# A change to a kernel

A Trainium2 kernel in raw Bass. Each change is traced through the code before it is run; then its result is given, and at the end why.

## The inputs

From the reference program:

~~~python
kernel_name = 'mk_xattn_ffn_d2_seqx_r8_412e62'
~~~

The reference program's inputs, by name, type and shape:

~~~text
x: float32 [8, 128, 256]
ctx_2048: float32 [8, 128, 256]
L0_xattn_encoding: float32 [2, 1, 1, 256, 8]
L0_xattn_Wq: float32 [128, 128]
L0_xattn_bq: float32 [128]
L0_xattn_Wk: float32 [128, 128]
L0_xattn_bk: float32 [128]
L0_xattn_Wv: float32 [128, 128]
L0_xattn_bv: float32 [128]
L0_xattn_Wm: float32 [128, 128]
L0_xattn_bm: float32 [128]
L0_ffn_router_weight: float32 [16, 256]
L0_ffn_e_bias: float32 [16]
L0_ffn_w_up: float32 [16, 256, 128]
L0_ffn_w_down: float32 [16, 128, 256]
L0_ffn_shared_up: float32 [256, 512]
L0_ffn_shared_down: float32 [512, 256]
L1_xattn_Wq: float32 [256, 256]
L1_xattn_Wk: float32 [256, 256]
L1_xattn_Wv: float32 [256, 256]
L1_ffn_W: float32 [256, 256]
L1_ffn_bias: float32 [256]
L1_ffn_rw1: float32 [64, 256]
L1_ffn_rb1: float32 [64]
L1_ffn_rw2: float32 [32, 64]
L1_ffn_rb2: float32 [32]
L1_ffn_A: float32 [16, 16, 256]
L1_ffn_B: float32 [16, 256, 16]
L1_ffn_gates: float32 [16]
~~~

## The kernel

This version passes the check below. Parts that the changes do not touch are left out, as marked.

~~~python
import itertools
import math
from contextlib import ExitStack
import numpy as np
import concourse.bass as bass
from concourse import mybir
F32 = mybir.dt.float32
BF16 = mybir.dt.bfloat16
I32 = mybir.dt.int32
ALU = mybir.AluOpType
ACT = mybir.ActivationFunctionType
AX_X = mybir.AxisListType.X
P = 128
NB = 8
# ... lines 15 to 18 left out
SCALE = HD ** -0.5
TERMS = 6
ROWS = 64
# ... lines 22 to 27 left out
INTER = 128
SHARED = 512
NCH = NE + SHARED // INTER
TOK = NB * P
HALF = TOK // 2
RH = 64
# ... lines 34 to 47 left out
    def then(self, ins):
        self.n += 1
        ins.then_inc(self.sem, 1)
        self.eng.wait_ge(self.sem, self.base + self.n)
# ... lines 52 to 56 left out
def build(nc, t, out):
    with ExitStack() as ctx:
# ... lines 59 to 111 left out
        before = sb("before", [P, P], BF16)
# ... lines 113 to 152 left out
        nrb1 = sb("nrb1", [2 * RH, 2])
        eh = sb("eh", [2 * RH, HALF // 2])
# ... lines 155 to 168 left out
        misc_free = sem("misc_free")
# ... lines 170 to 279 left out
        def tile_w(n, t_):
            at = 2 * (n % 2) + t_
            return f32_of(qstk[0])[:, at * D:(at + 1) * D]
# ... lines 283 to 291 left out
        def gather_buf(b, k):
            at = (2 * b + k) * D + (2 * b + k >= NB) * (NCH - NE) * INTER
            return wup.rearrange("p f e i -> p (f e i)")[:, at:at + D]
# ... lines 295 to 336 left out
                    A_AT[use_] = A_END
                    A_END += banks_of(use_)
        def first_use(start, uses, steps, flags, b):
            if isinstance(b, int):
                return start + sum(count(uses, steps, flags, x) for x in range(b))
            per = count(uses, steps, flags, 1)
            return start + count(uses, steps, flags, 0) - per + per * b
        CHUNK = NCH // 4
        FFN_IN = 16 * (2 * 4 + 2)
        B_EARLY = 6
        N_SHARED = NCH - NE
        SHARED_OF = ((0, 4), (4, 2), (6, 2))
        B_END = A_END
        C_PRO = [("v", 0), ("xT", 0), ("q", 0), ("xT", 1), ("q", 1), ("qT", 0), ("qT", 1)]
        C_GONE = [("v", 0), ("xT", 0), ("xT", 1), ("q", 0), ("qT", 0), ("q", 1), ("qT", 1)]
        C_BANK = {("v", 0): 4, ("xT", 0): 5, ("q", 0): 6, ("xT", 1): 0, ("q", 1): 1, ("qT", 0): 2, ("qT", 1): 2}
        def pro_bank(kind, b):
            return psum[:, C_BANK[kind, b], :]
        def pro_full(kind, b):
            return B_END + C_PRO.index((kind, b)) + 1
        def pro_gone(kind, b):
            return B_END + C_GONE.index((kind, b)) + 1
# ... lines 359 to 365 stand in the diff
                u += {1: [("xT", 2)], 3: [("q", 2)], 4: [("v", 1)], 6: [("qT", 2)]}.get(spot, [])
            u += [("qT", b + 2)] if spot == 3 and 0 < b < NB - 2 else []
            u += [("o", b - 1)] if spot == 4 and b else []
# ... lines 369 to 375 stand in the diff
        def bank_of(*use):
            return misc(C_FIRST + USES.index(use))
        def by_act(use):
            return use[0] in ("dxT", "wide", "v", "xT") and use != ("v", 1)
        def gone_v(*use):
            assert not by_act(use)
            return C_FIRST + len([x for x in USES[:USES.index(use) + 1] if not by_act(x)])
        def gone_a(*use):
            assert by_act(use)
            return len([x for x in USES[:USES.index(use) + 1] if by_act(x)])
        def wait_gone(engine, use):
            if by_act(use):
                engine.wait_ge(x_copied, gone_a(*use))
            else:
                engine.wait_ge(misc_free, gone_v(*use))
        def d_xn(b):
            return sq[:, (b % 2) * D:(b % 2 + 1) * D] if b % 4 >= 2 else xn[b % 2][:]
        N_RAW = 3
        def raw(b):
            return prob[2][:, b * 2 * D:(b + 1) * 2 * D] if b < 2 else f32_of(qstk[2])[:, 0:2 * D]
        def wide_bank(b):
            return bank_of("wide", 7) if b == 7 else psum[:, b - N_RAW, :]
# ... lines 398 to 406 stand in the diff
        def y_banks(c):
            return psum[:, 2:4, :] if c == 0 else psum[:, 7:8, :]
        def shared_rows(c):
            first, n = SHARED_OF[c]
            return slice(first * P, (first + n) * P)
        def shared_width(c):
            return SHARED_OF[c][1] * P
        def stack_rows(par, ten, half):
            return scr[par, ten].rearrange("(k r) n -> r k n", r=P)[:, 4 * half:4 * half + 4, :]
        def parts_count(b):
            return 96 * (b // SETS + 1) + 16 * (b % SETS == 0)
        def ones_of(eng, par):
            halves = vt[par][:].rearrange("m a (g t j) r -> m (a g) t j r", g=2, t=2)
            eng.memset(halves[:, :, 0, :, 24:25], 1.0)
            eng.memset(halves[:, :, 1, :, 17:18], 1.0).then_inc(pv_free, 1)
        def add_factors(eng):
            eng.tensor_tensor(qk[:], rope_ab[:, 0], rope_ab[:, 1], ALU.add).then_inc(qk_ready, 1)
        def take_rest(eng, par):
            eng.tensor_tensor(qk_rest[:], qk[:], parts[par][:, :, 0, :], ALU.subtract).then_inc(rest_done, 1)
        def take_third(eng, par, tens=slice(0, 2)):
            eng.tensor_tensor(parts[par][:, tens, 2, :], qk_rest[:, tens, :], parts[par][:, tens, 1, :], ALU.subtract
                              ).then_inc(lo_done, 1)
        block = ctx.enter_context(nc.Block())
        @block.sync
        def _(sp):
# ... lines 432 to 481 left out
            def max_rows(b, half, ready):
                sp.wait_ge(misc_free, ready)
# ... lines 484 to 512 left out
            for dst, name in ((wc[:], "wc"), (wd[:], "wd"), (wb[:], "wb"), (w1[:], "w1"), (w2[:], "w2"),
                              (nrb1[:, 0:1], "rb1")):
# ... lines 515 to 580 left out
        def _(pe):
# ... lines 582 to 592 left out
            def max_scores(par, pair, banks):
                for nb in range(2):
                    for s in range(2):
                        rows = slice(ROWS * s, ROWS * s + ROWS)
# ... lines 597 to 606 left out
            def scores(b, k, first=False):
# ... lines 608 to 611 left out
                for mb in range(2):
                    for s in range(2):
                        rows = slice(ROWS * s, ROWS * s + ROWS)
# ... lines 615 to 633 left out
            def turn_x(b):
                pe.wait_ge(xn_ready, NB + b + 1)
                if b < 2:
                    pe.wait_ge(misc_free, A_END)
# ... lines 638 to 646 left out
            for use in PROLOGUE[1:]:
                kind, b = use[0:2]
                u = PRO_AT[use]
                if u + banks_of(use) > 3:
                    pe.wait_ge(misc_free, u - 3 + banks_of(use))
# ... lines 652 to 668 left out
            def a_use(use, bank, u):
                kind, b = use[0:2]
                pe.wait_ge(misc_free, u - 3 + banks_of(use))
# ... lines 672 to 802 left out
            project_keys(3)
            up(0, 0)
            up(0, 1)
            experts = []
            for n in range(2 * N_SHARED):
                down(n // N_SHARED, n % N_SHARED)
                if n + 2 < 2 * N_SHARED:
                    up((n + 2) // N_SHARED, (n + 2) % N_SHARED)
                if n in (3, 4):
                    pe.wait_ge(owner_ready, 1)
                    experts.extend(counted(mybir.EngineType.PE, 16 * (n - 3), min(16 * (n - 2), TILES)))
            def products_wide(b, bank):
                pe.wait_ge(x_copied, gone_a("dxT", b))
                for f in range(2):
                    last = nc.tensor.matmul(bank, xnT[:, f, b * P:(b + 1) * P], wd[:, f, :], start=(f == 0), stop=(f == 1))
                return last
            def d_use(kind, n, bank):
                if kind == "dxT":
                    pe.wait_ge(xn_ready, 3 * NB + n + 1)
                    transposes([d_xn(n)[:, f * P:(f + 1) * P] for f in range(2)], bank)
                elif kind == "wide":
                    products_wide(n, bank).then_inc(misc_full, 1)
# ... lines 825 to 837 stand in the diff
                    last.then_inc(misc_full, 1)
            def wait_bank(use):
                i = USES.index(use)
                if i < 2:
                    pe.wait_ge(misc_free, C_FIRST + i - 1)
                else:
                    wait_gone(pe, USES[i - 2])
            def c_use(kind, b, bank):
                if kind == "xT":
                    pe.wait_ge(xn_ready, 2 * NB + b + 1)
                    transposes([xn[b % 2][:, f * P:(f + 1) * P] for f in range(2)], bank)
                elif kind == "q":
                    if b < 2:
                        pe.wait_ge(misc_free, pro_gone("xT", b))
                    else:
                        wait_gone(pe, ("xT", b))
                    for f in range(2):
                        last = nc.tensor.matmul(bank[:, 0:D], xT1[:, f, :], wc[:, f, 0:D], start=(f == 0), stop=(f == 1))
                    last.then_inc(misc_full, 1)
                elif kind == "qT":
                    transposes([qkn[:, 0, f * P:(f + 1) * P] for f in range(2)], bank)
                elif kind == "v":
# ... lines 860 to 866 left out
            def scores_c(b, k):
# ... lines 868 to 874 left out
                if b == 0 and k < 2:
                    pe.wait_ge(stacked_a, k + 1)
                    pe.wait_ge(misc_free, pro_gone("q", 1) if k == 0 else pro_gone("qT", 1))
                if b == 0 and k % 2:
                    pe.wait_ge(stacked_v, k // 2 + 1)
                for pp in range(2):
                    for ch in range(2):
                        for s in range(2):
                            at, rows = 2 * pp + ch, slice(ROWS * s, ROWS * s + ROWS)
                            last = nc.tensor.matmul(exp_buf(k)[:, s, at * P:(at + 1) * P],
# ... lines 885 to 888 left out
            def pv_c(b, par, k):
# ... lines 890 to 893 left out
                for pp in range(2):
                    for j in range(4):
                        h = 4 * pp + j
                        at = 4 * (j % 2) + 2 * pp + j // 2
                        g = 2 * (k % 2) + pp
                        last = nc.tensor.matmul(pv_bank(k // 2)[32 * j:32 * j + 32, g * P:(g + 1) * P],
                                                v[:, 8 * k + h, 8:40], prob[k % 2][:, at * P:(at + 1) * P],
# ... lines 901 to 952 left out
            def place_queries(part, made):
                pe.wait_ge(made, NB + 1)
                for g, kp in itertools.product(range(4), range(2)):
                    rows = slice(32 * g, 32 * g + 32)
# ... lines 957 to 970 left out
            pe.wait_ge(misc_free, pro_gone("q", 0))
# ... lines 972 to 978 left out
            pe.wait_ge(misc_free, pro_gone("q", 1))
# ... lines 980 to 982 left out
            def ring(*use):
                wait_bank(use)
                (d_use if use[0] in ("dxT", "wide", "dh", "dlg") else c_use)(*use, bank_of(*use))
            for b in range(NB):
                for spot in range(2 * C_STEPS):
                    step = spot // 2
                    if spot % 2:
                        pv_c(b, b % 2, step)
                    elif step < C_STEPS - 1:
                        scores_c(b, step + 1)
                    elif b + 1 < NB:
                        scores_c(b + 1, 0)
                    for use in c_uses(b, spot):
                        ring(*use)
            def wide(b):
                products_wide(b, wide_bank(b)).then_inc(wide_done, 1)
            def flip_wxa(b):
                if b >= 2:
                    pe.wait_ge(wt_done, b - 1)
                    pe.wait_ge(result, min(b - 1, N_RAW))
                pe.wait_ge(wxa_done, b + 1)
                for f in range(2):
                    last = nc.tensor.transpose(psum[:, 6 + b % 2, f * P:(f + 1) * P], wxa[b % 4][:, f * P:(f + 1) * P],
                                               eye[:])
                last.then_inc(wt_full, 1)
            def delta(b):
                pe.wait_ge(wt_done, b + 1)
                for f in range(2):
# ... lines 1011 to 1038 stand in the diff
                    flip_wxa(b + 1)
                delta(b)
        @block.scalar
        def _(act):
            def exps(b, k):
                act.wait_ge(st_full, b * PAIRS + k + 1)
                nc.scalar.activation(prob[(b * PAIRS + k) % 3][:], exp_buf(k).rearrange("p a n -> p (a n)"), ACT.Exp,
                                     scale=SCALE).then_inc(exp_done, 1)
            def first_parts(b):
                act.wait_ge(qk_ready, b + 2)
                if b >= 2:
                    act.wait_ge(parts_out[(b - 2) % SETS], parts_count(b - 2))
                nc.scalar.copy(parts[b % 2][:, :, 0, :], qk[:]).then_inc(hi_done, 1)
            def second_parts(b):
                act.wait_ge(rest_done, b + 1)
                nc.scalar.copy(parts[b % 2][:, :, 1, :], qk_rest[:]).then_inc(mid_done, 1)
            def take_values(b):
                u = A_AT["v+wm", b - 1]
                act.wait_ge(misc_full, u + 1)
                if b >= 2:
                    act.wait_ge(pv_done, QUADS * (b - 1))
                nc.scalar.copy(vt[b % 2][:, :, :, 8:16], misc(u)[:, 0:D].rearrange("m (a h d) -> m a h d", a=2, d=HD)
                               ).then_inc(v_taken, 1)
# ... lines 1062 to 1068 left out
            def up_weights(first):
                e = slice(first, first + CHUNK)
                act.dma_start(wup[:, :, e, :], t["wup"][:, :, e, :]).then_inc(ffn_in, 16)
            def down_weights(first):
                e = slice(first, first + CHUNK)
# ... lines 1074 to 1111 left out
            nc.scalar.activation(sc[:], sc[:], ACT.Exp, scale=-1.0).then_inc(sig_ready, 1)
# ... lines 1113 to 1145 left out
            for n in range(TILE_PAIRS):
                if n + 1 < TILE_PAIRS:
                    take_weights(n + 1)
                wide = len(tiles_of(n)) * P
                act.wait_ge(u_full, n + 1)
                nc.scalar.activation(rel[n % 2][:, 0:wide], psum[:, n % 2, 0:wide], ACT.Relu).then_inc(r_done, 1)
                act.wait_ge(r_done, n + 1)
                nc.scalar.activation(act2[n % 2][:, 0:wide], rel[n % 2][:, 0:wide], ACT.Square).then_inc(s_done, 1)
# ... lines 1154 to 1165 left out
            def guess_roots(b):
                act.wait_ge(ss_ready, b + 1)
                nc.scalar.activation(log_s[:], ss[b % 2][:], ACT.Ln, bias=eps_v[:, b:b + 1], scale=1.0
                                     ).then_inc(log_done, 1)
                act.wait_ge(log_done, 2 * b + 1)
                nc.scalar.activation(guess[b % 2][:, 0, :], log_s[:], ACT.Exp, bias=lead[:], scale=-0.5
# ... lines 1172 to 1181 left out
            def second_parts_c(gone, par):
                act.wait_ge(misc_free, gone)
                nc.scalar.copy(parts[par][:, 0, 1, :], qk_rest[:, 0, :]).then_inc(mid_done, 1)
            def take_xT_c(b):
                act.wait_ge(misc_full, full("xT", b))
                nc.scalar.copy(xT1[:], bank_of("xT", b)[:, 0:D].rearrange("p (f n) -> p f n", f=2)).then_inc(x_copied, 1)
            def take_v_c(b):
                act.wait_ge(misc_full, full("v", b))
                act.wait_ge(pv_done, NB * QUADS + (b - 1) * C_STEPS)
                nc.scalar.copy(vt[b % 2][:].rearrange("m a h r -> m (a h) r")[:, :, 8:16],
                               bank_of("v", b)[:, 0:D].rearrange("m (h d) -> m h d", d=HD)).then_inc(x_copied, 1)
            def stack_placed(g):
                act.wait_ge(placed, g + 1)
                nc.scalar.copy(qstk[0][:, 2 * g:2 * g + 2, :].rearrange("p k n -> p (k n)"), psum[:, 4 + g, :]
                               ).then_inc(stacked_a, 1)
            def pro_split(b):
                act.wait_ge(parts_out[b], parts_count(NB - 2 + b))
                first_parts_c(pro_full("qT", b), pro_bank("qT", b), b, None)
                second_parts_c(pro_gone("qT", b), b)
            squares(0, pro_full("q", 0), pro_bank("q", 0))
            guess_roots(0)
            squares(1, pro_full("q", 1), pro_bank("q", 1))
            pro_split(0)
            guess_roots(1)
            for g in (0, 2):
                stack_placed(g)
# ... lines 1208 to 1214 stand in the diff
                nc.scalar.copy(xnT[:, :, b * P:(b + 1) * P], bank_of("dxT", b)[:, 0:D].rearrange("p (f n) -> p f n", f=2)
                               ).then_inc(x_copied, 1)
            def take_wide(b):
                act.wait_ge(misc_full, full("wide", b))
                nc.scalar.copy(raw(b), bank_of("wide", b)).then_inc(x_copied, 1)
            def guess_ln(j, first, n):
                blocks = slice(first, first + n)
                act.wait_ge(ln_ready, j + 1)
                nc.scalar.activation(ln_log[:, blocks], ln_v[:, blocks], ACT.Ln).then_inc(ln_step, 1)
                act.wait_ge(ln_step, 3 * j + 1)
                nc.scalar.activation(ln_g[:, 0, blocks], ln_log[:, blocks], ACT.Exp, bias=lead[:], scale=-0.5
                                     ).then_inc(ln_step, 1)
                act.wait_ge(ln_step, 3 * j + 2)
                nc.scalar.activation(ln_g[:, 1, blocks], ln_g[:, 0, blocks], ACT.Square).then_inc(ln_step, 1)
            def gap_exp(c):
                act.wait_ge(gap_done, c + 1)
                nc.scalar.activation(top_i[:, 0:4], top_i[:, 0:4], ACT.Exp).then_inc(egap_done, 1)
            for b in range(NB):
                for k in range(C_STEPS):
                    act.wait_ge(st_full, NB * PAIRS + b * C_STEPS + k + 1)
                    nc.scalar.activation(prob[k % 2][:], exp_buf(k).rearrange("p a n -> p (a n)"), ACT.Exp,
                                         scale=SCALE).then_inc(exp_done, 1)
                    if k == 0:
                        if b == 1:
                            first_parts_c(full("qT", 2), bank_of("qT", 2), 0, 0)
                            second_parts_c(gone_v("qT", 2), 0)
                        if 0 < b < NB - 2:
                            squares(b + 2, full("q", b + 2), bank_of("q", b + 2))
                        if b == 6:
                            take_dxT(0)
                            take_dxT(1)
                        if b == 7:
                            guess_ln(1, 4, 2)
                    if k == 1:
                        if 0 < b < NB - 2:
                            guess_roots(b + 2)
                        if b + 1 < NB and by_act(("v", b + 1)):
                            take_v_c(b + 1)
                        if b == 6:
                            take_dxT(2)
                            take_dxT(3)
                        if b == 0 and by_act(("xT", 2)):
                            take_xT_c(2)
                    if k == 2:
                        if b == 0:
                            squares(2, full("q", 2), bank_of("q", 2))
                        if b == 5:
                            guess_ln(0, 0, 4)
                        if 0 < b < NB - 2:
# ... lines 1264 to 1272 stand in the diff
                        elif b < NB - 2:
                            second_parts_c(gone_v("qT", b + 2), b % 2)
                        if b + 3 < NB and by_act(("xT", b + 3)):
# ... lines 1276 to 1297 stand in the diff
            for b in range(2, NB):
                take_wxa(b)
        @block.gpsimd
        def _(pool):
            steps = Steps(pool, pool_step)
            def rotate(ready):
                pool.wait_ge(misc_free, ready)
                add_factors(nc.gpsimd)
            def rest(b, par):
                pool.wait_ge(hi_done, b + 1)
                take_rest(nc.gpsimd, par)
            def third(b, par):
                pool.wait_ge(mid_done, b + 1)
                take_third(nc.gpsimd, par)
            def negate(ready, half):
                pool.wait_ge(misc_free, ready)
                part = [mpart[:, half].rearrange("n b (s q p) -> n b s q p", s=2, q=3)[:, :, :, q, :] for q in range(3)]
                m, x, zero = (v.rearrange("n b (s p) -> n b s p", s=2) for v in (mneg[:, half], mx[:, half], zeros[:]))
                steps.then(nc.gpsimd.tensor_tensor(m, zero, x, ALU.subtract))
                for q in range(2):
                    steps.then(nc.gpsimd.tensor_tensor(part[q], m, zero, ALU.add))
                    steps.then(nc.gpsimd.tensor_tensor(m, m, part[q], ALU.subtract))
                nc.gpsimd.tensor_tensor(part[2], m, zero, ALU.add).then_inc(neg_done, 1)
# ... lines 1321 to 1352 left out
            for b in range(NB):
# ... lines 1354 to 1357 left out
                if b + 3 < NB:
                    rotate(A_AT["k", b + 3] + 1)
                    rest(b + 3, (b + 3) % 2)
                    if b + 4 < NB:
                        pool.wait_ge(misc_free, PRO_AT["q", 2] + 1 if b == 0 else A_AT["q", b + 2] + 1)
# ... lines 1363 to 1380 left out
            for g, (part, (first, n)) in itertools.product(range(4), enumerate(((0, 3), (3, 2), (5, 1)))):
                rows_g = slice(32 * g, 32 * g + 32)
# ... lines 1383 to 1390 left out
                    nc.gpsimd.indirect_dma_start(sorted_x, row_of(slots, k, b), ffn_x(b), None).then_inc(scattered, 16)
            def gather(b):
                for k in range(2):
                    nc.gpsimd.indirect_dma_start(gather_buf(b, k), None, sorted_y, row_of(y_slots, k, b)
                                                 ).then_inc(gathered[b], 16)
            for p in range(CTX_PAIRS):
                pool.wait_ge(k_mid, p + 1)
                nc.gpsimd.tensor_tensor(k_parts(p)[:, :, 2, :], qk_rest[:], k_parts(p)[:, :, 1, :], ALU.subtract
                                        ).then_inc(k_lo, 1)
            def third_c(b):
                pool.wait_ge(mid_done, NB + b + 1)
                take_third(nc.gpsimd, b % 2, 0)
            pool.wait_ge(y_slots_ready, 1)
            for r in range(OUT_DEPTH):
                pool.wait_ge(y_stored[r], 16 * times_of(r, TILE_PAIRS, OUT_DEPTH))
            for b in range(6):
                gather(b)
            third_c(0)
            for b in (6, 7):
                gather(b)
            for b in range(1, NB):
                third_c(b)
# ... lines 1413 to 1419 stand in the diff
                    pool.wait_ge(x_copied, gone_a("wide", b))
                    last = nc.gpsimd.tensor_tensor(xall[:, b, :], xall[:, b, :], raw(b)[:, 0:D], ALU.add)
                last.then_inc(based, 1)
        @block.vector
        def _(dve):
            steps = Steps(dve, dve_step)
            def rsqrt(o, var, scale, eps, n, work=None):
                v, a = work or (rs_v[:, 0:n], rs_a[:, 0:n])
                steps.then(nc.vector.tensor_scalar(v, var, scale * ROOT_GAIN ** 2,
                                                   eps if not isinstance(eps, float) else eps * ROOT_GAIN ** 2,
                                                   ALU.mult, ALU.add))
                steps.then(nc.vector.tensor_scalar(o.bitcast(I32), v.bitcast(I32), -0.5, float(RSQRT_GUESS),
                                                   ALU.mult, ALU.add))
                for gain in (1.0, STEP_GAIN):
                    steps.then(nc.vector.tensor_tensor(a, o, v, ALU.mult))
                    steps.then(nc.vector.tensor_tensor(a, a, o, ALU.mult))
                    steps.then(nc.vector.scalar_tensor_tensor(out=a, in0=a, scalar=-10 / 3 * gain, in1=a,
                                                              op0=ALU.add, op1=ALU.mult))
                    steps.then(nc.vector.scalar_tensor_tensor(out=o, in0=a, scalar=5.0 * gain ** 2, in1=o,
                                                              op0=ALU.add, op1=ALU.mult))
            def rows_of(b):
                return xall[:, b, :] if isinstance(b, int) else xall[:, bass.ds(b, 1), :].rearrange("p o n -> p (o n)")
# ... lines 1442 to 1462 left out
            def factors(ten, bank):
# ... lines 1464 to 1467 left out
                last.then_inc(misc_free, 1)
# ... lines 1469 to 1471 left out
            def row_max(pair, s, bank):
                half, p4 = pair // 4, pair % 4
                nc.vector.tensor_reduce(mx[:, half, :, 4 * s + p4:4 * s + p4 + 1],
                                        bank.rearrange("n (b m) -> n b m", b=2), AX_X, ALU.max).then_inc(misc_free, 1)
            def take_maxT(half, bank):
                nc.vector.tensor_copy(mT[:, half, :], bank.bitcast(BF16)[0:24, 0:D]).then_inc(misc_free, 1)
# ... lines 1478 to 1481 left out
            def flip(b):
# ... lines 1483 to 1485 left out
                nc.vector.reciprocal(den[:].rearrange("p (x t) -> p x t", t=2),
# ... lines 1487 to 1504 left out
            for use in PROLOGUE:
# ... lines 1506 to 1508 left out
                if kind == "cb":
                    nc.vector.tensor_scalar(cb[:], misc(u)[:, 0:1], cols[:, 5:6], None, ALU.add).then_inc(misc_free, 1)
                elif kind == "v":
                    take_values(0, misc(u)).then_inc(misc_free, 1)
# ... lines 1513 to 1517 left out
                else:
# ... lines 1519 to 1521 left out
                    if (kind, b) == ("q", 0):
                        dve.wait_ge(misc_free, u + 1)
# ... lines 1524 to 1536 left out
            def a_use(use, bank, u):
# ... lines 1538 to 1553 left out
                else:
                    if b + 1 < NB:
                        dve.wait_ge(v_taken, b + 1)
                    if b:
                        add_output(b - 1, bank).then_inc(misc_free, 1)
                    else:
                        nc.vector.drain().then_inc(misc_free, 1)
            for b in range(NB):
                for spot in range(2 * PAIRS):
# ... lines 1563 to 1576 left out
                    if spot == 9 and b == NB - 1:
                        dve.wait_ge(misc_free, A_AT["v+wm", b] + 1)
# ... lines 1579 to 1616 left out
            steps.then(nc.vector.reciprocal(sc[:], sc[:]))
# ... lines 1618 to 1674 left out
            def expert_weights():
# ... lines 1676 to 1682 left out
                steps.then(nc.vector.reciprocal(top[1][:], top[0][:]))
# ... lines 1684 to 1687 left out
            steps.then(nc.vector.tensor_scalar(nrb1[:, 1:2], nrb1[:, 0:1], -1.0, None, ALU.mult))
# ... lines 1689 to 1746 left out
            def scale_queries(b, bank):
# ... lines 1748 to 1753 left out
                nc.vector.tensor_tensor(heads(qkn[:, 0]), heads(bank[:, 0:D]),
                                        rs[:].unsqueeze(2).broadcast_to((P, 32, HD)), ALU.mult).then_inc(misc_free, 1)
            def c_use(kind, par, bank, b):
                if kind == "xT":
                    nc.vector.tensor_copy(xT1[:], bank[:, 0:D].rearrange("p (f n) -> p f n", f=2)
                                          ).then_inc(misc_free, 1)
                elif kind == "q":
# ... lines 1761 to 1764 left out
                    elif b == 7:
                        dve.wait_ge(misc_free, gone_v("o", 3))
                        ln_stats(0, 4)
                    scale_queries(b, bank)
                elif kind == "qT":
# ... lines 1770 to 1773 left out
                    nc.vector.tensor_tensor(qk_rest[:, 0, :], bank[:, 0:D], parts[par][:, 0, 0, :], ALU.subtract
                                            ).then_inc(misc_free, 1)
                elif kind == "v":
                    nc.vector.tensor_copy(vt[par][:].rearrange("m a h r -> m (a h) r")[:, :, 8:16],
                                          bank[:, 0:D].rearrange("m (h d) -> m h d", d=HD)).then_inc(misc_free, 1)
                else:
                    nc.vector.tensor_tensor(rows_of(b), bank[:, 0:D], rows_of(b), ALU.add).then_inc(misc_free, 1)
            def divide_c(b, i):
# ... lines 1782 to 1785 left out
                steps.then(nc.vector.reciprocal(den[:, 0:16], cells[:, :, HD]))
# ... lines 1787 to 1837 left out
            center(3, 1)
            def filled(*use):
                dve.wait_ge(misc_full, full(*use))
                return bank_of(*use)
            def ln_stats(first, n):
                blocks = slice(first, first + n)
                steps.then(bn_stats_of(first, n))
                for b in range(first, first + n):
                    last = nc.vector.bn_aggr(mv[:, b, :], stats[:, b, :])
                steps.then(last)
                nc.vector.tensor_scalar(ln_v[:, blocks], mv[:, blocks, 1], float(HD), HD * LN_EPS, ALU.mult, ALU.add
                                        ).then_inc(ln_ready, 1)
            def ln_roots(j, first, n):
                blocks = slice(first, first + n)
                dve.wait_ge(ln_step, 3 * j + 3)
                steps.then(nc.vector.tensor_tensor(rs_a[:, blocks], ln_v[:, blocks], ln_g[:, 1, blocks], ALU.mult))
                steps.then(nc.vector.scalar_tensor_tensor(out=rstd[:, blocks], in0=rs_a[:, blocks], scalar=3 * HD / KAPPA,
                                                          in1=ln_g[:, 0, blocks], op0=ALU.subtract, op1=ALU.mult,
                                                          reverse0=True))
            def ln_normalize(b):
                if b >= 4:
                    dve.wait_ge(misc_full, full("dxT", b - 4))
# ... lines 1860 to 1871 stand in the diff
                row = rows[:, NE:2 * NE].unsqueeze(1).broadcast_to((P, 4, NE))
                nc.vector.tensor_tensor(lg, bank[:, 0:4 * NE].rearrange("p (b e) -> p b e", e=NE), row, ALU.add
                                        ).then_inc(misc_free, 1)
            def first_picks(n):
                lg, h0 = sel_s[:, 0:4, :], hot[0][:, 0:4, :]
                dve.wait_ge(misc_free, gone_v("dlg", n))
                pick(h0, top[0][:, 0:4], lg, 4, NE)
                drop(lg, h0)
            def second_picks():
                lg, h1 = sel_s[:, 0:4, :], hot[1][:, 0:4, :]
                pick(h1, top[1][:, 0:4], lg, 4, NE)
                nc.vector.tensor_tensor(top_i[:, 0:4], top[1][:, 0:4], top[0][:, 0:4], ALU.subtract
                                        ).then_inc(gap_done, 1)
            def weights_of(c):
                h0, h1 = hot[0][:, 0:4, :], hot[1][:, 0:4, :]
                dve.wait_ge(egap_done, c + 1)
                steps.then(nc.vector.tensor_scalar(top[0][:, 0:4], top_i[:, 0:4], 1.0, None, ALU.add))
                steps.then(nc.vector.reciprocal(top[0][:, 0:4], top[0][:, 0:4]))
                steps.then(nc.vector.tensor_tensor(top[1][:, 0:4], top_i[:, 0:4], top[0][:, 0:4], ALU.mult))
                steps.then(nc.vector.tensor_tensor(h0, h0, spread(top[0][:, 0:4], 4, NE), ALU.mult))
                steps.then(nc.vector.tensor_tensor(h1, h1, spread(top[1][:, 0:4], 4, NE), ALU.mult))
                steps.then(nc.vector.tensor_tensor(comb[:, 4 * c:4 * c + 4, :], h0, h1, ALU.add))
            for b in range(NB):
                for spot in range(2 * C_STEPS):
                    if spot in (3, 7):
                        divide_c(b, spot // 7)
                    if b == 5 and spot == 3:
                        ln_roots(0, 0, 4)
                        ln_normalize(0)
                        ln_normalize(1)
                    for kind, n in c_uses(b, spot):
                        if by_act((kind, n)) or kind == "dh":
# ... lines 1904 to 1915 stand in the diff
                    if spot == 4 and b + 4 < NB:
                        add_experts(b + 4, 1)
                    if b == 5 and spot == 4:
                        ln_normalize(2)
                        ln_normalize(3)
                    if b == 6 and spot == 4:
# ... lines 1922 to 1929 stand in the diff
                else:
                    dve.wait_ge(x_copied, gone_a("wide", b))
                if b >= 4:
                    dve.wait_ge(wt_full, b - 3)
                src = raw(b) if b < N_RAW else wide_bank(b)
                nc.vector.tensor_tensor(wxa[b % 4][:].rearrange("p (e r) -> p e r", e=NE),
                                        src[:, D:2 * D].rearrange("p (e r) -> p e r", e=NE),
                                        spread(comb[:, b, :], NE, D // NE), ALU.mult).then_inc(wxa_done, 1)
            def finish(b):
                dve.wait_ge(delta_done, b + 1)
                dve.wait_ge(based, b + 1)
                nc.vector.tensor_tensor(xall[:, b, :], delta_bank(b), xall[:, b, :], ALU.add).then_inc(result, 1)
            dve.wait_ge(misc_free, gone_v("o", 6))
            ln_stats(6, 1)
# ... lines 1944 to 1955 stand in the diff
            take_logits(1)
# ... lines 1957 to 1970 stand in the diff
    a = {k: np.asarray(v) for k, v in inp.items()}
    half, p4, s, d = np.meshgrid(np.arange(2), np.arange(4), np.arange(2), np.arange(HD), indexing="ij")
    c0 = (16 * d + 8 * half + 4 * s + p4).ravel()
    c0_rot = (16 * (d ^ 1) + 8 * half + 4 * s + p4).ravel()
    dd = d.ravel()
    k_, s_, d_ = np.meshgrid(np.arange(PAIRS), np.arange(2), np.arange(HD), indexing="ij")
    v0 = (16 * d_ + 8 * (k_ // 4) + 4 * s_ + k_ % 4).ravel()
    j_, g_, e_ = np.meshgrid(np.arange(4), np.arange(4), np.arange(HD), indexing="ij")
    kk = 2 * g_ + j_ // 2
    o0 = (16 * e_ + 8 * (kk // 4) + 4 * (j_ % 2) + kk % 4).ravel()
    wq, wk, wv, wm = (a[f"L0_xattn_W{x}"] for x in "qkvm")
    bq, bk, bv, bm = (a[f"L0_xattn_b{x}"] for x in "qkvm")
    wa = np.concatenate([wq[c0].T, wq[c0_rot].T, wk[c0].T, wk[c0_rot].T, wv[v0].T, wm[:, o0].T], axis=1)
    sign = np.where(dd % 2, 1.0, -1.0).astype(np.float32)
    one = (((np.arange(P) % 16) >= 5) & ((np.arange(P) % 16) < 11)).astype(np.float32)
    cols = np.stack([bq[c0], bq[c0_rot], bk[c0], bk[c0_rot], bv[o0], bm, sign, one], axis=1)
    enc = a["L0_xattn_encoding"].reshape(2, D, HD)
    rope = np.concatenate([enc[0].T[dd], enc[1].T[dd]], axis=1)
    bf16 = mybir.dt.np(BF16)
    def blocks(w):
        return w.reshape(2, P, -1).transpose(1, 0, 2)
    up = a["L0_ffn_w_up"].reshape(NE, 2, P, INTER).transpose(2, 1, 0, 3)
# ... lines 1993 to 2027 left out
~~~

## The check

Each version is built for the chip and then run in the instruction-level simulator with its race detector on. The run must end, and the outputs must be finite and agree with the reference within bounds. A version can fail by a data race, a semaphore race, a deadlock, NaN or inf, wrong values, a read of memory that it has not written, or a refusal by the build. The simulator fills memory that was never written with NaN and refuses most reads of bytes that still belong to an earlier tile.

## Change 1, to the kernel above

~~~diff
--- before.py
+++ after.py
@@ -359,7 +359,7 @@
         C_STEPS = 4
         C_FIRST = B_END + len(C_PRO)
         D_EARLY = {(5, 7): [("dxT", 0), ("dxT", 1)], (6, 1): [("dxT", 2), ("dxT", 3)], (6, 3): [("wide", 0)],
-                   (6, 5): [("dh", 0)], (7, 1): [("dlg", 0)], (7, 3): [("dxT", 4), ("dxT", 5)], (7, 5): [("dh", 1)]}
+                   (6, 5): [("dh", 0)], (7, 3): [("dlg", 0)]}
         def c_uses(b, spot):
             u = [("v", b + 1)] if spot == 0 and 0 < b < NB - 1 else []
             if b == 0:
@@ -369,7 +369,8 @@
             u += [("xT", b + 3)] if spot == 5 and b + 3 < NB else []
             u += [("q", b + 3)] if spot == 7 and b + 3 < NB else []
             return u + D_EARLY.get((b, spot), [])
-        D_USES = [("o", 7), ("dxT", 6), ("dxT", 7), ("dh", 2), ("wide", 1), ("dlg", 1), ("wide", 2), ("wide", 7)]
+        D_USES = [("wide", 1), ("o", 7), ("wide", 2), ("dxT", 4), ("dxT", 5), ("dxT", 6), ("dxT", 7), ("dh", 1),
+                  ("dlg", 1), ("wide", 7)]
         USES = [use_ for b_ in range(NB) for spot_ in range(2 * C_STEPS) for use_ in c_uses(b_, spot_)] + D_USES
         def full(*use):
             return C_FIRST + USES.index(use) + 1
@@ -398,9 +399,7 @@
         def delta_bank(b):
             return psum[:, 6 + b % 2, D:2 * D] if b < N_RAW else wide_bank(b)[:, 0:D]
         def dh_blocks(n):
-            return ((0, 1, 2, 3), (4, 5), (6, 7))[n]
-        def dh_cols(n):
-            return (slice(0, 2 * P), slice(0, P), slice(P, 2 * P))[n]
+            return range(4 * n, 4 * n + 4)
         def xt_bank(b):
             return psum[:, 4 + b % 2, :]
         wm_bank, lg_bank, rank_bank = psum[:, 6, 0:D], psum[:, 7, 0:NB * NE], psum[:, 6, 0:P + NE]
@@ -825,13 +824,13 @@
                 elif kind == "dh":
                     pe.wait_ge(x_copied, gone_a("dxT", dh_blocks(n)[-1]))
                     for i, b in enumerate(dh_blocks(n)):
-                        at = dh_cols(n).start + i // 2 * P
+                        at = i // 2 * P
                         for f in range(2):
                             last = nc.tensor.matmul(bank[RH * (i % 2):RH * (i % 2) + RH, at:at + P], w1[:, f, :],
                                                     xnT[:, f, b * P:(b + 1) * P], start=(f == 0), stop=(f == 1))
                     last.then_inc(misc_full, 1)
                 else:
-                    pe.wait_ge(misc_free, gone_v("dh", 2 * n))
+                    pe.wait_ge(misc_free, gone_v("dh", n))
                     for j in range(4):
                         last = nc.tensor.matmul(bank[:, j * NE:(j + 1) * NE], eh[:, (j // 2) * P:(j // 2 + 1) * P],
                                                 w2[:, j % 2, :], start=True, stop=True)
@@ -1011,28 +1010,28 @@
                     last = nc.tensor.matmul(delta_bank(b), wxaT[b % 2][:, f, :], wb[:, f, :],
                                             start=(f == 0 and b < N_RAW), stop=(f == 1), skip_group_check=True)
                 last.then_inc(delta_done, 1)
+            ring("wide", 1)
+            ring("o", 7)
             pe.wait_ge(exp_done, NB * (PAIRS + C_STEPS) + 1)
             wide(3)
-            ring("o", 7)
+            ring("wide", 2)
+            for b in range(4, NB):
+                ring("dxT", b)
+            ring("dh", 1)
             wide(4)
-            ring("dxT", 6)
-            ring("dxT", 7)
-            ring("dh", 2)
-            ring("wide", 1)
             ring("dlg", 1)
-            ring("wide", 2)
+            wide(5)
             pe.wait_ge(pv_free, 3 * NB + 2)
             flip_wxa(0)
             flip_wxa(1)
+            wide(6)
             delta(0)
             delta(1)
-            wide(5)
             flip_wxa(2)
             flip_wxa(3)
+            ring("wide", 7)
             delta(2)
             delta(3)
-            wide(6)
-            ring("wide", 7)
             flip_wxa(4)
             for b in range(4, NB):
                 if b + 1 < NB:
@@ -1208,7 +1207,7 @@
             pro_split(1)
             def silu_exp(n):
                 act.wait_ge(misc_full, full("dh", n))
-                nc.scalar.activation(eh[:, dh_cols(n)], bank_of("dh", n)[:, dh_cols(n)], ACT.Exp, bias=nrb1[:, 1:2], scale=-1.0
+                nc.scalar.activation(eh[:], bank_of("dh", n)[:, 0:2 * P], ACT.Exp, bias=nrb1[:, 1:2], scale=-1.0
                                      ).then_inc(eh_done, 1)
             def take_dxT(b):
                 act.wait_ge(misc_full, full("dxT", b))
@@ -1264,9 +1263,6 @@
                             first_parts_c(full("qT", b + 2), bank_of("qT", b + 2), b % 2, (b + 1) // 2)
                         if b == 6:
                             take_wide(0)
-                        if b == 7:
-                            take_dxT(4)
-                            take_dxT(5)
                     if k == 3:
                         if b == 0:
                             guess_roots(2)
@@ -1276,22 +1272,20 @@
                             take_xT_c(b + 3)
                         if b == 6:
                             silu_exp(0)
-                        if b == 7:
-                            silu_exp(1)
             def take_wxa(b):
                 act.wait_ge(wt_full, b + 1)
                 if b >= 2:
                     act.wait_ge(delta_done, b - 1)
                 nc.scalar.copy(wxaT[b % 2][:], psum[:, 6 + b % 2, 0:D].rearrange("p (f n) -> p f n", f=2)
                                ).then_inc(wt_done, 1)
+            take_wide(1)
             guess_ln(2, 6, 1)
             guess_ln(3, 7, 1)
-            take_dxT(6)
-            take_dxT(7)
-            silu_exp(2)
+            take_wide(2)
+            for b in range(4, NB):
+                take_dxT(b)
+            silu_exp(1)
             gap_exp(0)
-            take_wide(1)
-            take_wide(2)
             take_wxa(0)
             take_wxa(1)
             gap_exp(1)
@@ -1413,7 +1407,7 @@
             for b in range(NB):
                 pool.wait_ge(xn_ready, 3 * NB + b + 1)
                 if b == 4:
-                    pool.wait_ge(misc_free, gone_v("dh", 2))
+                    pool.wait_ge(misc_free, gone_v("dh", 1))
                 last = nc.gpsimd.tensor_tensor(xall[:, b, :], xall[:, b, :], rows[:, 4 * NE:4 * NE + D], ALU.add)
                 if b < N_RAW:
                     steps.then(last)
@@ -1860,12 +1854,11 @@
                 nc.vector.tensor_scalar(d_xn(b), xall[:, b, :], mv[:, b, 0:1], rstd[:, b:b + 1], ALU.subtract, ALU.mult
                                         ).then_inc(xn_ready, 1)
             def silu(n):
-                at = dh_cols(n)
                 dve.wait_ge(eh_done, n + 1)
-                steps.then(nc.vector.tensor_scalar(eh[:, at], eh[:, at], 1.0, None, ALU.add))
-                steps.then(nc.vector.reciprocal(eh[:, at], eh[:, at]))
-                nc.vector.scalar_tensor_tensor(out=eh[:, at], in0=bank_of("dh", n)[:, at], scalar=nrb1[:, 0:1],
-                                               in1=eh[:, at], op0=ALU.add, op1=ALU.mult).then_inc(misc_free, 1)
+                steps.then(nc.vector.tensor_scalar(eh[:], eh[:], 1.0, None, ALU.add))
+                steps.then(nc.vector.reciprocal(eh[:], eh[:]))
+                nc.vector.scalar_tensor_tensor(out=eh[:], in0=bank_of("dh", n)[:, 0:2 * P], scalar=nrb1[:, 0:1],
+                                               in1=eh[:], op0=ALU.add, op1=ALU.mult).then_inc(misc_free, 1)
             def take_logits(n):
                 bank = filled("dlg", n)
                 lg = sel_s[:, 0:4, :]
@@ -1904,12 +1897,7 @@
                             continue
                         if kind == "dlg":
                             take_logits(n)
-                            ln_roots(1, 4, 2)
-                            ln_normalize(4)
-                            ln_normalize(5)
                             continue
-                        if kind == "o" and b == 7:
-                            first_picks(0)
                         if kind == "v" and b:
                             dve.wait_ge(pv_done, NB * QUADS + b * C_STEPS)
                         c_use(kind, n % 2, filled(kind, n), n)
@@ -1922,8 +1910,6 @@
                         dve.wait_ge(misc_free, gone_v("o", 5))
                         ln_stats(4, 2)
                         silu(0)
-                    if b == 7 and spot == 5:
-                        silu(1)
             def weigh(b):
                 if b >= N_RAW:
                     dve.wait_ge(wide_done, b - N_RAW + 1) if b < 7 else dve.wait_ge(misc_full, full("wide", 7))
@@ -1944,12 +1930,16 @@
             c_use("o", 1, filled("o", 7), 7)
             dve.wait_ge(misc_free, gone_v("o", 7))
             ln_stats(7, 1)
+            ln_roots(1, 4, 2)
+            ln_normalize(4)
+            ln_normalize(5)
             ln_roots(2, 6, 1)
             ln_normalize(6)
             ln_roots(3, 7, 1)
             ln_normalize(7)
+            first_picks(0)
             second_picks()
-            silu(2)
+            silu(1)
             weights_of(0)
             weigh(0)
             weigh(1)
@@ -1957,14 +1947,16 @@
             first_picks(1)
             weigh(2)
             weigh(3)
+            second_picks()
             finish(0)
+            weights_of(1)
             finish(1)
-            second_picks()
-            weights_of(1)
+            weigh(4)
+            weigh(5)
             finish(2)
+            weigh(6)
             finish(3)
-            for b in range(4, NB):
-                weigh(b)
+            weigh(7)
             for b in range(4, NB):
                 finish(b)
 def layouts(inp):
~~~

### Trace

1. The diff in order.
 - D_EARLY: `("dlg", 0)` moves from (7,1) to (7,3); dxT 4 and 5 and the middle `dh` leave the loop.
 - D_USES becomes wide1, o7, wide2, dxT4, dxT5, dxT6, dxT7, dh1, dlg1, wide7. It drives ring banks, `misc_full`, `misc_free` and `x_copied`.
 - `dh_blocks` becomes two groups of four; `dh_cols` goes.
 - PE: `at` in `dh`, the `dlg` wait, and the tail order change.
 - Act: `silu_exp` takes all of `eh`; the b=7 copies go; the tail is reordered.
 - Pool: its wait names `("dh", 1)`.
 - DVE: `silu` takes all of `eh`; the roots and normalizations of 4 and 5, `first_picks(0)`, `second_picks`, `weights_of(1)` and the weigh/finish order move.

2. Names and shapes. `eh` is [2*RH, HALF // 2], so [128, 256], which is 2P columns. For dh1, blocks 4, 5, 6, 7 give rows 0/64/0/64 and `at` 0, 0, 128, 128: four 64x128 pieces that fill 128x256, just what `bank_of("dh", n)[:, 0:2 * P]` reads. `dlg` reads `eh[:, (j // 2) * P:...]` with `w2[:, j % 2, :]`, which matches that packing. The pieces share a bank, but each `start`/`stop` pair finishes before the next starts, so bits cleared by a later `start` belong to finished sums. No printed line still uses `dh_cols` or `("dh", 2)`.

3. The ring. USES now ends: v7, dxT2, dxT3, wide0, o5, dh0, dlg0, o6, wide1, o7, wide2, dxT4, dxT5, dxT6, dxT7, dh1, dlg1, wide7. PE issues `ring` in the same order: wide1, o7, (wide 3), wide2, dxT4 to 7, dh1, (wide 4), dlg1, ..., wide7. So `full` = C_FIRST + index + 1 holds; `wide(b)` increments `wide_done` instead and does not disturb the count.

4. Does DVE increment `misc_free` in USES order? In the loop: o5, then `silu(0)` for dh0, then `take_logits(0)` at (7,3), then o6 at (7,4). In the tail: o7, `silu(1)`, `take_logits(1)`. The list without by_act uses is o5, dh0, dlg0, o6, o7, dh1, dlg1: equal. Act's `x_copied` order is wide0, wide1, wide2, dxT4, 5, 6, 7, equal too. wide7 is counted by `by_act` but never copied; it is last, and nothing calls `gone_a("wide", 7)` because `weigh(7)` waits `full("wide", 7)`.

5. Bank waits through `USES[i - 2]`: wide1 on dlg0 (DVE), o7 on o6, wide2 on wide1 (Act), dxT4 on o7, dxT5 on wide2, dxT6 on dxT4, dxT7 on dxT5, dh1 on dxT6, dlg1 on dxT7, wide7 on dh1. The definition of `misc` is left out, but the ring depth is not touched.

6. Can the first half of the tail lock? PE issues wide1 once dlg0 is taken, then o7 once o6 is taken. DVE runs `ln_stats(6, 1)`, o7 and `ln_stats(7, 1)`. Act runs `take_wide(1)`, then `guess_ln(2, 6, 1)` and `guess_ln(3, 7, 1)`, which wait for `ln_ready` 3 and 4; both come from DVE without any need of `take_wide(2)`. PE's `wide(3)` waits for the exps, all issued by Act before its tail. wide2 waits only for wide1's copy. No cycle so far.

7. DVE next: `ln_roots(1, 4, 2)` waits `ln_step` 6, supplied by `guess_ln(1, 4, 2)` in Act's b=7, k=0. `ln_normalize(4)` waits `full("dxT", 0)`, and 5 to 7 wait for dxT1 to 3, all issued earlier; this protects the `d_xn` buffers. Normalizations stay in order 0..7, so `3 * NB + n + 1` remains right for PE and Pool. Act then copies dxT4 to 7; PE's dh1 waits `gone_a("dxT", 7)`; `silu_exp(1)` gives `eh_done` 2, which `silu(1)` awaits. `gap_done` 1 is raised before `silu(1)`, so `gap_exp(0)` is not blocked.

8. Is `eh` overwritten while dlg0 still reads it? `silu_exp(1)` waits for dh1's `misc_full`, and dh1 follows dlg0 on PE. The Trainium skill's tensor engine page says matmuls start and complete in program order, so dlg0 has finished reading. Then dlg1 waits `gone_v("dh", n)` with n=1 for the second `silu`.

9. Routing scratch. `first_picks(0)` now sits directly before `second_picks()`, which reads `lg` just written by `drop`. Is that read ordered? The skill's vector page warns that a same-engine read after write without a wait can be stale. The body of `drop` is left out. In `first_picks`, `drop(lg, h0)` reads `h0` straight after `pick` with no outer wait, so at least `pick` must wait internally; for `drop` the printed lines do not decide. No printed line shows a fault. The logits in `sel_s` survive from (7,3) until `take_logits(1)`, which comes after `second_picks`.

10. Second half of the tail. DVE: weigh 0, 1, `take_logits(1)`, `first_picks(1)`, weigh 2, 3, `second_picks`, finish 0. weigh 3 needs `wide_done` 1. finish 0 needs `delta_done` 1: PE passes dlg1, `wide(5)`, flips 0 and 1 (`wxa_done` 2), `wide(6)`, then delta 0 on `wt_done` 1. Act supplies that after `gap_exp(0)`. `based` 1 needs only wide0 on Pool.
 `weights_of(1)` waits `egap_done` 2: Act reaches `gap_exp(1)` after take_wxa 0 and 1, neither of which needs a finish. finish 1 follows delta 1.

11. weigh 4 waits `wide_done` 2 and `wt_full` 1; weigh 5 waits 3 and 2: met. PE flip 2 waits `result` 1, flip 3 `result` 2 and `wxa_done` 4: met by finish 0, 1 and weigh 3. Ring wide7 needs dh1 gone: met. Delta 2 then feeds finish 2. weigh 6 waits `wide_done` 4 and `wt_full` 3. finish 3 needs delta 3, not flip 4. weigh 7 waits for wide7 and `wt_full` 4, both before delta 2. flip 4 waits `result` 3 and `wxa_done` 5; flip 7 gets `wxa_done` 8. Every wait ends.

12. Bank conflicts in 6 and 7. Delta 0 writes bank 6 after Act's copy (`wt_done` 1); flip 2 after finish 0; delta 2 after `wt_done` 3; flip 4 after finish 2. Bank 7 goes alike with flip 3 on `result` 2 and flip 5 on `result` 3. The moved `wide` calls use banks 0 to 3, behind the `exp_done` wait. Delta 3 accumulates on bank 0 after weigh 3 through `wxa_done` 4, and no other `start` lands there between. wide7 is the last use in its ring bank, so its bits also survive until delta 7.

13. Buffers of moved reads. `take_wide(1)` writes `prob[2]`, while the loop uses `prob[k % 2]`. `take_wide(2)` writes `qstk[2]` after wide2's `misc_full`, behind every scores matmul on PE. `wxa[b % 4]` is guarded by `wt_full` b-3. Pool's wait at b=4 is met by `silu(1)`, before any finish that needs `based` 5.

14. Counts, ring order and waits agree throughout. The riskiest new access is `silu_exp(1)` over the whole of `eh`, closed by `act.wait_ge(misc_full, full("dh", n))`; the unseen end of `drop` leaves a small doubt. The forecast is that the version passes.

Verdict before the run: it passes the check (chance of passing: 88 in 100).

### Result

The version passed the check.

## Why change 1 passed

A near version deadlocked:

~~~text
DeadlockException: Deadlock detected!
simulate(): machine quiescent with 34 timeline(s) still parked — deadlock:
  core 0 I-3483: parked on SemWait { wait: SyncWait { sync_type: semaphore, id: 174, ant_name: Some("x_copied"), wait_mode: sem_ge_imm, wait_value: Some(19), wait_reg: None }, receive_overhead_ns: 29 }
  core 0 I-402: parked on SemWait { wait: SyncWait { sync_type: semaphore, id: 178, ant_name: Some("result"), wait_mode: sem_ge_imm, wait_value: Some(1), wait_reg: None }, receive_overhead_ns: 0 }
[cut]
~~~

From that version to this one:

~~~diff
--- before.py
+++ after.py
@@ -370,5 +370,5 @@
             u += [("q", b + 3)] if spot == 7 and b + 3 < NB else []
             return u + D_EARLY.get((b, spot), [])
-        D_USES = [("wide", 1), ("o", 7), ("dxT", 4), ("dxT", 5), ("dxT", 6), ("dxT", 7), ("dh", 1), ("wide", 2),
+        D_USES = [("wide", 1), ("o", 7), ("wide", 2), ("dxT", 4), ("dxT", 5), ("dxT", 6), ("dxT", 7), ("dh", 1),
                   ("dlg", 1), ("wide", 7)]
         USES = [use_ for b_ in range(NB) for spot_ in range(2 * C_STEPS) for use_ in c_uses(b_, spot_)] + D_USES
@@ -1015,11 +1015,11 @@
             pe.wait_ge(exp_done, NB * (PAIRS + C_STEPS) + 1)
             wide(3)
-            wide(4)
+            ring("wide", 2)
             for b in range(4, NB):
                 ring("dxT", b)
             ring("dh", 1)
+            wide(4)
+            ring("dlg", 1)
             wide(5)
-            ring("wide", 2)
-            ring("dlg", 1)
             pe.wait_ge(pv_free, 3 * NB + 2)
             flip_wxa(0)
@@ -1282,9 +1282,9 @@
             guess_ln(2, 6, 1)
             guess_ln(3, 7, 1)
+            take_wide(2)
             for b in range(4, NB):
                 take_dxT(b)
             silu_exp(1)
             gap_exp(0)
-            take_wide(2)
             take_wxa(0)
             take_wxa(1)
~~~

The place most easily broken is the order on PE between `wide(4)` and `ring("dxT", 4)`. `products_wide` begins with `pe.wait_ge(x_copied, gone_a("dxT", b))`, so `wide(4)` needs Act's copy of `dxT` 4, and Act copies only after PE has made the transpose in `ring("dxT", b)`.

The near version put `wide(4)` straight after `wide(3)`, ahead of `for b in range(4, NB):` and its rings. Seventeen uses taken by Act precede `D_USES`: six `v`, six `xT`, four `dxT` and `("wide", 0)`. In that version `("wide", 1)` is 18 and `("dxT", 4)` is 19, which is the message's `x_copied` with `wait_value: Some(19)`. PE waits for a copy whose source it issues later. The wait for `result` 1 is likely a consumer behind it; its lines are left out.

Here `("wide", 2)` is 19 and `("dxT", 4)` is 20. `wide(4)` follows `ring("dh", 1)`, which already waits `gone_a("dxT", dh_blocks(n)[-1])`, 23, so its own wait is met on arrival. The code and the message give the rule: an in-order queue must issue a producer before it waits on that producer's consumer.

On a chip. No chip run of this version is shown, and a pass in the simulator leaves that open.

The trace in hindsight. The forecast was right. The nearest deciding step is 7, which has dh1 wait for `dxT` 7's copy; no step checks the wait inside `products_wide` for the moved `wide(4)`, the one the near version broke on. Step 6, "wide2 waits only for wide1's copy": it also waits for `dxT` 2's copy, 15, below wide1's 18 on the same counter. Step 10, "based 1 needs only wide0 on Pool": Pool also waits for `xn_ready` 25. Both omissions are harmless. Step 9 left `drop` open, its lines being left out; the pass settles that for the simulator only. Step 5 left `misc` unexamined, its definition being left out; the bank waits that step lists stand.

To carry over. When matmuls are moved along PE's queue, open each helper, read the copy count it waits for, and check that the same queue issues that copy's source earlier.
